# Attention stage: bank rotation of the score and max-score units, home of the transposed row maximum, and placement of the sum, reciprocal and scale work

A Trainium2 kernel in raw Bass, reviewed for correctness before it was run.

## The reference

~~~python
import numpy as np
import jax
import jax.numpy as jnp
def _softmax(x, axis=-1):
    return jax.nn.softmax(x, axis=axis)
def _gelu(x):
    return jax.nn.gelu(x, approximate=True)
def _silu(x):
    return jax.nn.silu(x)
def _sigmoid(x):
    return jax.nn.sigmoid(x)
def _layernorm(x, axis=-1, eps=1e-05):
    m = jnp.mean(x, axis=axis, keepdims=True)
    v = jnp.var(x, axis=axis, keepdims=True)
    return (x - m) / jnp.sqrt(v + eps)
def _scatter_add(tgt, idx, src, axis=0):
    return tgt.at[idx].add(src)
def _segment_sum(src, seg, n):
    return jax.ops.segment_sum(src, seg, n)
kernel_name = 'mk_prb_d1_jaxref_r2_8f7a01'
def setup_inputs(seed: int=0):
    np.random.seed(seed)
    _w = jnp.asarray
    def _L0_attn_setup():
        import jax, jax.numpy as jnp
        import numpy as np
        import math
        N_HEADS = 16
        DIM = 512
        B, S = (2, 1024)
        def _split_heads(x, n_heads):
            b, s, d = x.shape
            dh = d // n_heads
            return x.reshape(b, s, n_heads, dh).transpose(0, 2, 1, 3)
        key = jax.random.key(seed)
        ks = jax.random.split(key, 9)
        std = 0.02
        inp = {'query': jax.random.normal(ks[0], (B, S, DIM), dtype=jnp.float32), 'mask': jnp.ones((B, S), dtype=jnp.int64), 'q_w': jax.random.normal(ks[1], (DIM, DIM), dtype=jnp.float32) * std, 'q_b': jnp.zeros((DIM,), dtype=jnp.float32), 'k_w': jax.random.normal(ks[2], (DIM, DIM), dtype=jnp.float32) * std, 'k_b': jnp.zeros((DIM,), dtype=jnp.float32), 'v_w': jax.random.normal(ks[3], (DIM, DIM), dtype=jnp.float32) * std, 'v_b': jnp.zeros((DIM,), dtype=jnp.float32), 'out_w': jax.random.normal(ks[4], (DIM, DIM), dtype=jnp.float32) * std, 'out_b': jnp.zeros((DIM,), dtype=jnp.float32)}
        return inp
    _L0_attn_in = _L0_attn_setup()
    def _L0_ffn_setup():
        import jax, jax.numpy as jnp
        import numpy as np
        D_MODEL = 512
        key = jax.random.key(seed)
        k_x, k_w, k_a1, k_a2 = jax.random.split(key, 4)
        x = jax.random.normal(k_x, (4, 1024, D_MODEL), dtype=jnp.float32)
        weight = jax.random.normal(k_w, (D_MODEL, D_MODEL), dtype=jnp.float32) * 0.02
        aux_weight1 = jax.random.normal(k_a1, (D_MODEL, D_MODEL), dtype=jnp.float32) * 0.02
        aux_weight2 = jax.random.normal(k_a2, (D_MODEL, D_MODEL), dtype=jnp.float32) * 0.02
        bias = jnp.zeros((D_MODEL,), dtype=jnp.float32)
        return {'x': x, 'weight': weight, 'aux_weight1': aux_weight1, 'aux_weight2': aux_weight2, 'bias': bias}
    _L0_ffn_in = _L0_ffn_setup()
    _d = {'L0_attn_query': _L0_attn_in['query'], 'L0_attn_mask': _L0_attn_in['mask'], 'L0_attn_q_w': _L0_attn_in['q_w'], 'L0_attn_q_b': _L0_attn_in['q_b'], 'L0_attn_k_w': _L0_attn_in['k_w'], 'L0_attn_k_b': _L0_attn_in['k_b'], 'L0_attn_v_w': _L0_attn_in['v_w'], 'L0_attn_v_b': _L0_attn_in['v_b'], 'L0_attn_out_w': _L0_attn_in['out_w'], 'L0_attn_out_b': _L0_attn_in['out_b'], 'L0_ffn_weight': _L0_ffn_in['weight'], 'L0_ffn_aux_weight1': _L0_ffn_in['aux_weight1'], 'L0_ffn_aux_weight2': _L0_ffn_in['aux_weight2'], 'L0_ffn_bias': _L0_ffn_in['bias']}
    _x0 = _d['L0_attn_query']
    _d['L0_attn_query'] = jax.random.normal(jax.random.fold_in(jax.random.key(seed), 1), (4, 2048, 512), dtype=_x0.dtype)
    del _x0
    return _d
def reference(L0_attn_query, L0_attn_mask, L0_attn_q_w, L0_attn_q_b, L0_attn_k_w, L0_attn_k_b, L0_attn_v_w, L0_attn_v_b, L0_attn_out_w, L0_attn_out_b, L0_ffn_weight, L0_ffn_aux_weight1, L0_ffn_aux_weight2, L0_ffn_bias):
    def _L0_attn_ref(query, mask, q_w, q_b, k_w, k_b, v_w, v_b, out_w, out_b):
        import jax, jax.numpy as jnp
        import numpy as np
        import math
        N_HEADS = 16
        DIM = 512
        B, S = (2, 1024)
        def _split_heads(x, n_heads):
            b, s, d = x.shape
            dh = d // n_heads
            return x.reshape(b, s, n_heads, dh).transpose(0, 2, 1, 3)
        b, s, d = query.shape
        h = N_HEADS
        dh = d // h
        scale = math.sqrt(dh)
        q = _split_heads(query @ q_w.T + q_b, h) / scale
        k = _split_heads(query @ k_w.T + k_b, h)
        v = _split_heads(query @ v_w.T + v_b, h)
        scores = jnp.einsum('bhqd,bhkd->bhqk', q, k)
        attn = jax.nn.softmax(scores.astype(jnp.float32), axis=-1).astype(query.dtype)
        ctx = jnp.einsum('bhqk,bhkd->bhqd', attn, v)
        ctx = ctx.transpose(0, 2, 1, 3).reshape(b, s, d)
        out = ctx @ out_w.T + out_b
        return out
    def _L0_ffn_ref(x, weight, aux_weight1, aux_weight2, bias):
        import jax, jax.numpy as jnp
        import numpy as np
        D_MODEL = 512
        h = jnp.einsum('btc,cd->btd', x, weight)
        h = jnp.einsum('btc,cd->btd', h, aux_weight1)
        h = jnp.einsum('btc,cd->btd', h, aux_weight2)
        return jnp.tanh(h + bias)
    x = L0_attn_query
    xn = _layernorm(x, axis=-1)
    x = x + _L0_attn_ref(xn, L0_attn_mask, L0_attn_q_w, L0_attn_q_b, L0_attn_k_w, L0_attn_k_b, L0_attn_v_w, L0_attn_v_b, L0_attn_out_w, L0_attn_out_b) + _L0_ffn_ref(xn, L0_ffn_weight, L0_ffn_aux_weight1, L0_ffn_aux_weight2, L0_ffn_bias)
    return x
_drawn_inputs = setup_inputs
def setup_inputs(seed=0):
    import zlib
    import numpy as np
    out = dict(_drawn_inputs(seed))
    spreads = {'L0_attn_q_b': (0.0, 0.8),
     'L0_attn_k_b': (0.0, 2.0),
     'L0_attn_v_b': (0.0, 0.315),
     'L0_attn_out_b': (0.0, 0.1),
     'L0_ffn_bias': (0.0, 0.1)}
    factors = {'L0_attn_q_w': 8.0, 'L0_attn_k_w': 8.0, 'L0_attn_v_w': 8.0}
    for name, (base, spread) in spreads.items():
        noise = np.random.default_rng([zlib.crc32(name.encode()), seed]).standard_normal(out[name].shape)
        drawn = base * np.exp(spread * noise) if base else spread * noise
        out[name] = jnp.asarray(drawn.astype(out[name].dtype))
    for name, factor in factors.items():
        out[name] = (out[name] * factor).astype(out[name].dtype)
    return out
~~~

## The kernel before

This version passed the check below.

Parts that the change does not touch are left out, as marked.

~~~python
from contextlib import ExitStack
import concourse.bass as bass
from concourse import mybir
F32 = mybir.dt.float32
F32R = mybir.dt.float32r
ACT = mybir.ActivationFunctionType
ALU = mybir.AluOpType
AX = mybir.AxisListType
P = 128
BATCH, SEQ, DIM = 4, 2048, 512
HEADS = 16
DH = DIM // HEADS
CT = DIM // P
BLK = 512
JT = BLK // P
BLOCKS = BATCH * SEQ // BLK
TB = SEQ // BLK
EPS = 1e-5
SCALE = float(DH) ** -0.5
DMA = 16
PRIME = 16
KT = SEQ // P
QT = SEQ // P
QB = SEQ // BLK
ALL_HEADS = BATCH * HEADS
GROUP = 4
ROWS = 3 * DH
MROW = ROWS
PROBS = 8
ST_BANKS = 3
SM_BANKS = 3
UNITS = KT * QB
PER_TILE = UNITS // KT
AHEAD = 3
TURN_UNIT = PER_TILE
TURN_BANK = 0
TURN_REUSE = 6
POOL_TILES = list(range(11))
DVE_TILES = [11, 12, 13]
POOL_SUM_KT, DVE_SUM_KT = 2, 4
CUT = 6
POOL_ADDS = len(POOL_TILES) - 1
DVE_CHUNKS = QB * (len(DVE_TILES) - 1)
PACK = SEQ // P
SUM_WORK = {7: (0,), 15: (1, 2, 3, 4), 23: (5, 6, 7)}
RECIP_UNIT, SCALE_UNIT = 39, 47
assert TURN_REUSE % SM_BANKS == TURN_BANK == (TURN_UNIT - 1) % SM_BANKS
def adds_after(kt):
    return max(1, POOL_TILES.index(kt))
def chunks_after(kt):
    return QB * max(1, DVE_TILES.index(kt))
def build_weights(nc, ctx, w, dram, keep):
    with ExitStack() as own:
        sb = lambda name, shape, dt=F32: own.enter_context(nc.sbuf_tensor(name, shape, dt))
        sem = lambda name: own.enter_context(nc.semaphore(name))
        raw = {n: sb(f"raw_{n}", [P, CT, DIM]) for n in ("a1", "w", "a2", "q", "k", "v", "o")}
        a1_t, w_t, m1 = sb("a1_t", [P, CT, DIM]), sb("w_t", [P, CT, DIM]), sb("m1", [P, CT, DIM])
        o_hi, o_lo = sb("o_hi", [P, CT, DIM], F32R), sb("o_lo", [P, CT, DIM], F32R)
        bank = own.enter_context(nc.psum_tensor("w_bank", [P, 8, BLK], F32))
        loaded = {n: sem(f"loaded_{n}") for n in raw}
        ident_ready, bank_ready, high_ready, bank_free = sem("ident_ready"), sem("bank_ready"), sem("high_ready"), sem("bank_free")
        small_loaded, wo_stored = sem("small_loaded"), sem("wo_stored")
# ... lines 63 to 67 left out
        plain = {"a1": a1_t, "w": w_t, "m1": m1}
        high = lambda n: o_hi if n == "o" else keep["w_hi"][:, split.get(n, 3)]
        low = lambda n: o_lo if n == "o" else keep["w_lo"][:, split.get(n, 3)]
        first_m1 = 2 * CT
        splits = [i for i, (_, n, _) in enumerate(banks) if n not in plain]
        block = own.enter_context(nc.Block())
        @block.sync
# ... lines 75 to 82 left out
        def _(pool):
            nc.gpsimd.memset(keep["ident"][:], 0.0).then_inc(ident_ready, 1)
            nc.gpsimd.memset(keep["ones"][:], 1.0)
            nc.gpsimd.memset(keep["power"][:], -0.5)
# ... lines 87 to 90 left out
        def _(act):
            act.dma_start(keep["qk_bias"][:, 0], w["q_b"].rearrange("(g p) -> p g", p=P),
                          allow_slow_non_contiguous=True).then_inc(small_loaded, DMA)
            act.dma_start(keep["qk_bias"][:, 1], w["k_b"].rearrange("(g p) -> p g", p=P),
                          allow_slow_non_contiguous=True).then_inc(small_loaded, DMA)
            for i, n in enumerate(("v_b", "ffn_b", "o_b")):
                act.dma_start(keep["row_bias"][:, i], w[n].partition_broadcast(P)).then_inc(small_loaded, DMA)
# ... lines 98 to 103 left out
        def _(dve):
            for i, (_, n, c) in enumerate(banks):
                if n in plain:
                    dve.wait_ge(bank_ready, i + 1)
                    nc.vector.tensor_copy(plain[n][:, c], bank[:, i % 8]).then_inc(bank_free, 1)
                else:
                    dve.wait_ge(high_ready, splits.index(i) + 1)
# ... lines 111 to 113 left out
        def _(pe):
            pe.wait_ge(ident_ready, 2)
            for i, (kind, n, c) in enumerate(banks):
# ... lines 117 to 124 left out
                else:
                    left, right = (a1_t, raw["a2"]) if kind == "m1" else (w_t, m1)
                    if c == 0:
                        pe.wait_ge(bank_free, first_m1 if kind == "m1" else first_m1 + CT)
                        if kind == "m1":
                            pe.wait_ge(loaded["a2"], DMA)
                    for r in range(CT):
                        last = nc.tensor.matmul(bank[:, i % 8], left[:, r, c * P:(c + 1) * P], right[:, r],
                                                start=(r == 0), stop=(r == CT - 1))
                last.then_inc(bank_ready, 1)
def three_passes(nc, out, left_hi, left_lo, right_hi, right_lo):
    for c in range(CT):
# ... lines 137 to 139 left out
def build_project(nc, x, dram, keep):
    with ExitStack() as own:
        sb = lambda name, shape, dt=F32: own.enter_context(nc.sbuf_tensor(name, shape, dt))
        sem = lambda name: own.enter_context(nc.semaphore(name))
# ... lines 144 to 149 left out
        turned = own.enter_context(nc.psum_tensor("turned", [P, CT, BLK], F32))
        RING = 4
        proj = own.enter_context(nc.psum_tensor("proj", [P, RING, BLK], F32))
# ... lines 153 to 159 left out
        UNITS = 2 * CT + 2 * JT
# ... lines 161 to 168 left out
        def _(sp):
# ... lines 170 to 178 left out
            def body(n, par, ahead):
                for t, names in enumerate((("q_hi", "q_lo"), ("k_hi", "k_lo"))):
                    sp.wait_ge(proj_free, PRIME + n * UNITS + CT * (t + 1))
                    sp.dma_start(channels(dram[names[0]], n), qk_hi[:, t].bitcast(F32)).then_inc(qk_stored[t], DMA)
                    sp.dma_start(channels(dram[names[1]], n), qk_lo[:, t].bitcast(F32)).then_inc(qk_stored[t], DMA)
                sp.wait_ge(proj_free, PRIME + n * UNITS + 2 * CT + JT)
                sp.dma_start(tokens(dram["v"], n), v_out[:]).then_inc(v_stored, DMA)
                sp.wait_ge(y_ready, n * JT + JT)
# ... lines 187 to 199 left out
        def _(pool):
# ... lines 201 to 203 left out
            def body(n, par, ahead):
                if ahead:
                    deviation(n + 1, 1 - par)
                for j in range(JT):
                    pool.wait_ge(tanh_ready, n * JT + j + 1)
                    nc.gpsimd.tensor_tensor(y_out[:, j], y_out[:, j], x_in[:, par, j], ALU.add).then_inc(half_y, 1)
                    pool.wait_ge(half_y, n * JT + j + 1)
                    nc.gpsimd.tensor_tensor(y_out[:, j], y_out[:, j], keep["row_bias"][:, 2], ALU.add).then_inc(y_ready, 1)
            deviation(0, 0)
            pairs(pool, body, True)
        @block.scalar
        def _(act):
            act.sem_inc(hi_ready, PRIME)
            def turn_high(n, par):
                for c in range(CT):
                    act.wait_ge(turned_ready, n * CT + c + 1)
                    nc.scalar.activation(xt_hi[:, par, c], turned[:, c], ACT.Copy).then_inc(xt_hi_ready, 1)
            def body(n, par, ahead):
                for t in range(2):
                    act.wait_ge(qk_stored[t], PRIME + n * (2 * DMA))
                    for g in range(CT):
                        u = t * CT + g
                        act.wait_ge(proj_ready, n * UNITS + u + 1)
                        nc.scalar.activation(qk_hi[:, t, g], proj[:, u % RING], ACT.Identity,
                                             bias=keep["qk_bias"][:, t, g:g + 1]).then_inc(hi_ready, 1)
                if ahead:
                    turn_high(n + 1, 1 - par)
                for j in range(JT):
                    act.wait_ge(proj_free, PRIME + n * UNITS + 2 * CT + JT + j + 1)
                    nc.scalar.activation(y_out[:, j], y_out[:, j], ACT.Tanh).then_inc(tanh_ready, 1)
            turn_high(0, 0)
            pairs(act, body, True)
        @block.vector
        def _(dve):
            dve.sem_inc(proj_free, PRIME)
            dve.sem_inc(xn_ready, PRIME)
            def moments(n, par):
                dve.wait_ge(x_loaded[par], PRIME + DMA * (n // 2 + 1))
                for j in range(JT):
                    last = nc.vector.bn_stats(stats[:, j], x_in[:, par, j])
                last.then_inc(stats_ready, 1)
            def aggregate(n):
                for j in range(JT):
                    last = nc.vector.bn_aggr(mean_var[:, j], stats[:, j])
                last.then_inc(mean_ready, 1)
                dve.wait_ge(mean_ready, n + 1)
                nc.vector.tensor_scalar(rstd[:], mean_var[:, :, 1], EPS, None, ALU.add).then_inc(var_ready, 1)
            def normalize(n, par):
                dve.wait_ge(rstd_ready, n + 1)
                for j in range(JT):
                    last = nc.vector.tensor_scalar(xn[:, j], x_in[:, par, j], mean_var[:, j, 0:1], rstd[:, j:j + 1],
                                                   ALU.subtract, ALU.mult)
                last.then_inc(xn_ready, 1)
            def turn_low(n, par):
                for c in range(CT):
# ... lines 259 to 261 left out
            def body(n, par, ahead):
# ... lines 263 to 277 left out
                for j in range(JT):
                    if j == 0:
                        dve.wait_ge(v_stored, PRIME + n * DMA)
                    u = 2 * CT + j
                    dve.wait_ge(proj_ready, n * UNITS + u + 1)
                    nc.vector.tensor_tensor(v_out[:, j], proj[:, u % RING], keep["row_bias"][:, 0],
                                            ALU.add).then_inc(proj_free, 1)
                for j in range(JT):
                    if j == 0:
                        dve.wait_ge(y_stored, PRIME + n * DMA)
                    u = 2 * CT + JT + j
                    dve.wait_ge(proj_ready, n * UNITS + u + 1)
                    nc.vector.tensor_tensor(y_out[:, j], proj[:, u % RING], keep["row_bias"][:, 1],
                                            ALU.add).then_inc(proj_free, 1)
            moments(0, 0)
            dve.wait_ge(stats_ready, 1)
# ... lines 294 to 298 left out
        def _(pe):
            w_hi, w_lo = keep["w_hi"], keep["w_lo"]
            def turn(n, par):
                pe.wait_ge(xn_ready, PRIME + n + 1)
                for c in range(CT):
                    for j in range(JT):
                        last = nc.tensor.transpose(turned[:, c, j * P:(j + 1) * P], xn[:, j, c * P:(c + 1) * P],
                                                   keep["ident"][:])
                    last.then_inc(turned_ready, 1)
            def body(n, par, ahead):
                pe.wait_ge(xt_lo_ready, n * CT + CT)
                x_hi = lambda c: xt_hi[:, par, c]
                x_lo = lambda c: xt_lo[:, par, c]
                for u in range(2 * CT):
                    t, g = divmod(u, CT)
                    pe.wait_ge(proj_free, PRIME + n * UNITS + u - RING + 1)
                    three_passes(nc, proj[:, u % RING], lambda c: w_hi[:, t, c, g * P:(g + 1) * P],
                                 lambda c: w_lo[:, t, c, g * P:(g + 1) * P], x_hi, x_lo).then_inc(proj_ready, 1)
                if ahead:
                    turn(n + 1, 1 - par)
                for u in range(2 * CT, UNITS):
                    t, j = divmod(u - 2 * CT, JT)
                    pe.wait_ge(proj_free, PRIME + n * UNITS + u - RING + 1)
                    three_passes(nc, proj[:, u % RING], lambda c: x_hi(c)[:, j * P:(j + 1) * P],
                                 lambda c: x_lo(c)[:, j * P:(j + 1) * P], lambda c: w_hi[:, 2 + t, c],
# ... lines 324 to 326 left out
def build_attend(nc, dram, out):
    with ExitStack() as own:
        sb = lambda name, shape, dt=F32: own.enter_context(nc.sbuf_tensor(name, shape, dt))
        ps = lambda name, shape: own.enter_context(nc.psum_tensor(name, shape, F32))
        sem = lambda name: own.enter_context(nc.semaphore(name))
# ... lines 332 to 351 left out
        scores_ready, probs_ready, tile_used = sem("scores_ready"), sem("probs_ready"), sem("tile_used")
        max_scores_ready, max_scores_read = sem("max_scores_ready"), sem("max_scores_read")
        row_max_ready, turned_ready, max_row_ready = sem("row_max_ready"), sem("max_turned"), sem("max_row_ready")
        pool_added, sums_ready, recip_ready, context_ready = sem("pool_added"), sem("sums_ready"), sem("recip_ready"), sem("context_ready")
        pv_copied, sums_copied, dve_added = sem("pv_copied"), sem("sums_copied"), sem("dve_added")
        sums_stored, sums_loaded, ratio_stored, ratio_loaded = sem("sums_stored"), sem("sums_loaded"), sem("ratio_stored"), sem("ratio_loaded")
        context_stored = [sem("context_stored0"), sem("context_stored1")]
        wo_hi, wo_lo = sb("wo_hi_sb", [P, CT, DIM], F32R), sb("wo_lo_sb", [P, CT, DIM], F32R)
        tiled = lambda t: t[:].rearrange("p (c t) -> p c t", c=CT)
        ctx_in = [tiled(q_st[0]).bitcast(F32), tiled(k_st[0]).bitcast(F32)]
        y_in = [tiled(pool_sum[0]), tiled(q_st[3]).bitcast(F32)]
        ctx_hi, ctx_lo = [tiled(q_st[2]), tiled(q_st[1])], [tiled(k_st[2]), tiled(k_st[1])]
        res = [tiled(probs[DVE_TILES[0] % PROBS]), tiled(probs[DVE_TILES[1] % PROBS])]
        out_banks = [sm_bank[:, 0], sm_bank[:, 1], sm_bank[:, 2], st_bank[:, 0]]
        assert len(out_banks) == JT and BLK == DIM
        w_loaded = sem("wo_loaded")
        ctx_loaded, y_loaded = [sem("ctx_loaded0"), sem("ctx_loaded1")], [sem("y_loaded0"), sem("y_loaded1")]
        hi_ready, lo_ready, bank_ready, res_ready = sem("ctx_hi_ready"), sem("ctx_lo_ready"), sem("out_bank_ready"), sem("res_ready")
        stored = [sem("stored0"), sem("stored1")]
        HEAD_DMAS = 7
        CTX_DMAS = QB
        def heads(eng, body):
            with eng.Fori(0, ALL_HEADS // GROUP - 1) as i:
                after = eng.snap(i + 1)
                for r in range(GROUP):
                    body(i * GROUP + r, r, GROUP, after * GROUP + (r + 1 - GROUP))
            for r in range(GROUP):
                body(ALL_HEADS - GROUP + r, r, GROUP - 1 - r, ALL_HEADS - GROUP + r + 1)
        def block_pairs(eng, body):
            with eng.Fori(1, BLOCKS // 2 - 1) as i:
                for par in range(2):
                    body(i * 2 + par, par, True)
            for par in range(2):
                body(BLOCKS - 2 + par, par, False)
        def read_before(u):
            return u - 2 if u else 0
        assert ST_BANKS == SM_BANKS == 3
        block = own.enter_context(nc.Block())
        @block.sync
        def _(sp):
            for s in (*head_loaded, *row_loaded, *context_stored, *stored):
                sp.sem_inc(s, PRIME)
            def load(h, r):
                rows = lambda t: dram[t][bass.ds(h * DH, DH), :]
                for i, t in enumerate(("q_hi", "q_lo", "q_hi")):
                    sp.dma_start(q_st[r][i * DH:(i + 1) * DH, :].bitcast(F32), rows(t)).then_inc(head_loaded[r], DMA)
                for i, t in enumerate(("k_hi", "k_hi", "k_lo")):
                    sp.dma_start(k_st[r][i * DH:(i + 1) * DH, :].bitcast(F32), rows(t)).then_inc(head_loaded[r], DMA)
                v_rows = dram["v"][bass.ds((h // HEADS) * SEQ, SEQ), bass.ds((h % HEADS) * DH, DH)]
                sp.dma_start(v_sb[r][:], v_rows.rearrange("(t p) d -> p t d", p=P)).then_inc(head_loaded[r], DMA)
            def load_row(h, r):
                sp.wait_ge(max_row_ready, h + 1)
                sp.dma_start(q_st[r][MROW:MROW + 1, :].bitcast(F32), max_row[:].bitcast(F32)).then_inc(row_loaded[r], DMA)
            def spread_ratios(h, r):
                sp.wait_ge(sums_copied, PRIME + h + 1)
                sp.dma_start(dram["sums"][r % 2:r % 2 + 1, :].rearrange("o (q t) -> (o q) t", q=QB),
                             sum_copy[r % 2][0:P:DH, :]).then_inc(sums_stored, DMA)
                sp.wait_ge(sums_stored, h * DMA + DMA)
# ... lines 410 to 414 left out
                sp.wait_ge(ratio_stored, h * DMA + DMA)
                for q in range(QB):
                    row = dram["ratio"][r % 2:r % 2 + 1, q * BLK:(q + 1) * BLK]
                    sp.dma_start(ratio[q * DH:(q + 1) * DH, :], row.broadcast_to([DH, BLK])).then_inc(ratio_loaded, DMA)
# ... lines 419 to 435 left out
            load_row(1, 1)
            def body(h, r, more, following):
                if more >= 2:
                    load_row(following + 1, (r + 2) % GROUP)
# ... lines 440 to 460 left out
            for s in context_stored:
                sp.wait_ge(s, PRIME + CTX_DMAS * DMA * ALL_HEADS // 2)
            def output(n, par, ahead):
                if ahead:
# ... lines 465 to 473 left out
        def _(pool):
            pool.sem_inc(pool_added, PRIME)
            nc.gpsimd.memset(ident[:], 0.0).then_inc(ident_zero, 1)
            nc.gpsimd.memset(ones[:], 1.0).then_inc(consts_ready, 1)
            pool.wait_ge(ident_zero, 1)
            nc.gpsimd.affine_select(out=ident[:], in_=ident[:], compare_op=ALU.not_equal, fill=1.0, base=0,
                                    pattern=[[-1, P]], channel_multiplier=1).then_inc(consts_ready, 1)
            def body(h, r, more, following):
                total = pool_sum[r % 2]
                for i, kt in enumerate(POOL_TILES[1:]):
                    if i == 0:
                        pool.wait_ge(sums_ready, PRIME + h - 1)
                    pool.wait_ge(probs_ready, PRIME + h * (KT * QB) + QB * (kt + 1))
                    if i == 0:
                        one = probs[POOL_TILES[0] % PROBS]
                    else:
                        pool.wait_ge(pool_added, PRIME + h * POOL_ADDS + i)
                        one = total
                    nc.gpsimd.tensor_tensor(total[:], one[:], probs[kt % PROBS][:], ALU.add).then_inc(pool_added, 1)
            heads(pool, body)
        @block.scalar
        def _(act):
            for s in (probs_ready, pv_copied, sums_copied):
                act.sem_inc(s, PRIME)
            def exps(h, kt):
                for q in range(QB):
                    if q == 0:
                        act.wait_ge(tile_used, PRIME + h * KT + kt - PROBS + 1)
                        old, back = ((kt - PROBS), 0) if kt >= PROBS else (kt - PROBS + KT, 1)
                        if old in POOL_TILES:
                            act.wait_ge(pool_added, PRIME + h * POOL_ADDS - back * POOL_ADDS + adds_after(old))
                        if old in DVE_TILES:
                            act.wait_ge(dve_added, PRIME + h * DVE_CHUNKS - back * DVE_CHUNKS + chunks_after(old))
                    act.wait_ge(scores_ready, h * (KT * QB) + kt * QB + q + 1)
                    nc.scalar.activation(probs[kt % PROBS][:, q * BLK:(q + 1) * BLK],
                                         st_bank[:, (kt * QB + q) % ST_BANKS], ACT.Exp,
                                         scale=SCALE).then_inc(probs_ready, 1)
            def copy_bank(h, r, bank, copies, ready, value, copied):
                act.wait_ge(ready, value)
                act.wait_ge(context_ready, PRIME + h - 1)
                nc.scalar.activation(copies[r % 2][:], bank[:], ACT.Copy).then_inc(copied, 1)
            def high(n, par):
                act.wait_ge(ctx_loaded[par], (n // 2) * DMA + DMA)
                act.wait_ge(res_ready, PRIME + n * JT - JT)
                nc.scalar.activation(ctx_hi[par], ctx_in[par], ACT.Copy).then_inc(hi_ready, 1)
            for kt in range(CUT):
                exps(0, kt)
            def body(h, r, more, following):
                for kt in range(CUT, KT):
                    exps(h, kt)
                if more == 0:
                    act.wait_ge(context_ready, PRIME + h)
                    high(0, 0)
                for kt in range(CUT):
                    if more:
                        exps(h + 1, kt)
                    if kt == 0:
                        copy_bank(h, r, pv_bank, pv_copy, tile_used, PRIME + h * KT + KT, pv_copied)
                        if more == 0:
                            high(1, 1)
                    if kt == DVE_SUM_KT:
                        copy_bank(h, r, sum_bank, sum_copy, sums_ready, PRIME + h + 1, sums_copied)
            heads(act, body)
            for n in range(2, 4):
                high(n, n % 2)
            block_pairs(act, lambda n, par, ahead: high(n + 2, par) if ahead else None)
        @block.vector
        def _(dve):
            dve.sem_inc(max_scores_read, PRIME)
            dve.sem_inc(context_ready, PRIME)
            dve.sem_inc(res_ready, PRIME)
            dve.sem_inc(row_max_ready, PRIME)
            for r in range(GROUP):
                nc.vector.memset(k_st[r][MROW:MROW + 1, :].bitcast(F32), 1.0).then_inc(consts_ready, 1)
            def negate(s):
                dve.wait_ge(turned_ready, s + 1)
                nc.vector.tensor_scalar(max_row[:], sm_bank[0:QT, TURN_BANK, 0:P], -1.0, None,
                                        ALU.mult).then_inc(max_row_ready, 1)
            def work(kind, n, h, r):
                if kind == "add":
                    i, q = divmod(n, QB)
                    cols = slice(q * BLK, (q + 1) * BLK)
                    kt = DVE_TILES[i + 1]
                    if n == 0:
                        dve.wait_ge(sums_ready, PRIME + h)
                    if q == 0:
                        dve.wait_ge(probs_ready, PRIME + h * UNITS + QB * (kt + 1))
                    if i and q == 0:
                        dve.wait_ge(dve_added, PRIME + h * DVE_CHUNKS + i * QB)
                    one = probs[DVE_TILES[0] % PROBS] if i == 0 else dve_sum
                    nc.vector.tensor_tensor(dve_sum[:, cols], one[:, cols], probs[kt % PROBS][:, cols],
                                            ALU.add).then_inc(dve_added, 1)
                elif kind == "recip":
                    dve.wait_ge(sums_loaded, h * DMA + DMA)
                    nc.vector.reciprocal(ratio_col[:], sums_col[:]).then_inc(recip_ready, 1)
                else:
                    dve.wait_ge(ratio_loaded, h * (QB * DMA) + QB * DMA)
                    dve.wait_ge(context_stored[r % 2], PRIME + (h // 2) * (CTX_DMAS * DMA))
                    nc.vector.tensor_tensor(ctx_out[r % 2][:], pv_copy[r % 2][:], ratio[:],
                                            ALU.mult).then_inc(context_ready, 1)
            def maxima(s, r, units=True, old=True, mid=True, new=True):
                for k in range(UNITS):
                    if k == TURN_UNIT and new:
                        negate(s - 1)
                    if units:
                        if k == 0:
                            dve.wait_ge(row_max_ready, PRIME + s)
                        dve.wait_ge(max_scores_ready, s * UNITS + k + 1)
                        nc.vector.tensor_reduce(part_max[:, k:k + 1], sm_bank[:, k % SM_BANKS], AX.X,
                                                ALU.max).then_inc(max_scores_read, 1)
                    if mid:
                        for n in SUM_WORK.get(k, ()):
                            work("add", n, s - 2, (r - 2) % GROUP)
                    if old and k == RECIP_UNIT:
                        work("recip", 0, s - 3, (r - 3) % GROUP)
                    if old and k == SCALE_UNIT:
                        work("scale", 0, s - 3, (r - 3) % GROUP)
                if units:
                    dve.wait_ge(max_scores_read, PRIME + s * UNITS + UNITS)
                    nc.vector.tensor_reduce(row_max[:], part_max[:].rearrange("p (q b) -> p q b", b=QB), AX.X,
                                            ALU.max).then_inc(row_max_ready, 1)
            dve.sem_inc(dve_added, PRIME)
            maxima(0, 0, old=False, mid=False, new=False)
            maxima(1, 1, old=False, mid=False)
            maxima(2, 2, old=False)
            def body(h, r, more, following):
                if more == 0:
                    low(0, 0)
                    low(1, 1)
                    dve.wait_ge(tile_used, PRIME + h * KT + KT)
                    results(0, 0)
                    work("recip", 0, h, r)
                    low(2, 0)
                    results(1, 1)
                    work("scale", 0, h, r)
                else:
                    maxima(following + 2, (r + 3) % GROUP, units=more >= 3, mid=more >= 1, new=more >= 2)
            def low(n, par):
                dve.wait_ge(hi_ready, n + 1)
                nc.vector.tensor_tensor(ctx_lo[par], ctx_in[par], ctx_hi[par].bitcast(F32),
                                        ALU.subtract).then_inc(lo_ready, 1)
            def results(n, par):
                dve.wait_ge(y_loaded[par], (n // 2) * DMA + DMA)
                dve.wait_ge(stored[par], PRIME + (n // 2) * DMA)
                for j in range(JT):
                    dve.wait_ge(bank_ready, n * JT + j + 1)
                    nc.vector.tensor_tensor(res[par][:, j], out_banks[j], y_in[par][:, j],
                                            ALU.add).then_inc(res_ready, 1)
            heads(dve, body)
            def output(n, par, ahead):
                if ahead or par == 0:
                    low(n + 1, 1 - par)
                results(n, par)
            block_pairs(dve, output)
        @block.tensor
        def _(pe):
            pe.sem_inc(tile_used, PRIME)
            pe.sem_inc(sums_ready, PRIME)
            pe.wait_ge(consts_ready, 2 + GROUP)
            def max_scores(s, r, k):
                q, b = divmod(k, QB)
                if k == 0:
                    pe.wait_ge(head_loaded[r], PRIME + (s // GROUP) * (HEAD_DMAS * DMA) + HEAD_DMAS * DMA)
                if k == TURN_REUSE and not (isinstance(s, int) and s == 0):
                    pe.wait_ge(max_row_ready, s)
                pe.wait_ge(max_scores_read, PRIME + s * UNITS + read_before(k))
                nc.tensor.matmul(sm_bank[:, k % SM_BANKS], q_st[r][0:ROWS, q * P:(q + 1) * P],
                                 k_st[r][0:ROWS, b * BLK:(b + 1) * BLK], start=True,
                                 stop=True).then_inc(max_scores_ready, 1)
            def scores(h, r, kt, q):
                u = kt * QB + q
                if u == 0:
                    pe.wait_ge(row_loaded[r], PRIME + (h // GROUP) * DMA + DMA)
                pe.wait_ge(probs_ready, PRIME + h * UNITS + read_before(u))
                nc.tensor.matmul(st_bank[:, u % ST_BANKS], k_st[r][0:ROWS + 1, kt * P:(kt + 1) * P],
                                 q_st[r][0:ROWS + 1, q * BLK:(q + 1) * BLK], start=True,
                                 stop=True).then_inc(scores_ready, 1)
            def spread(bank, left, right, start, stop):
                for q in range(QB):
                    last = nc.tensor.matmul(bank[q * DH:(q + 1) * DH, :], left, right[:, q * BLK:(q + 1) * BLK],
                                            start=start, stop=stop)
                return last
            def use(h, r, kt):
                if kt == 0:
                    pe.wait_ge(pv_copied, PRIME + h)
                pe.wait_ge(probs_ready, PRIME + h * (KT * QB) + QB * (kt + 1))
                tile = probs[kt % PROBS]
                last = spread(pv_bank, v_sb[r][:, kt], tile, kt == 0, kt == KT - 1)
                if kt in direct:
                    if kt == direct[0]:
                        pe.wait_ge(sums_copied, PRIME + h)
                    last = spread(sum_bank, ones[:], tile, kt == direct[0], False)
                last.then_inc(tile_used, 1)
            def add_partial(h, r, kt):
                if kt == POOL_SUM_KT:
                    pe.wait_ge(pool_added, PRIME + h * POOL_ADDS + POOL_ADDS)
                    spread(sum_bank, ones[:], pool_sum[r % 2], False, False)
                if kt == DVE_SUM_KT:
                    pe.wait_ge(dve_added, PRIME + h * DVE_CHUNKS + DVE_CHUNKS)
                    spread(sum_bank, ones[:], dve_sum, False, True).then_inc(sums_ready, 1)
            direct = [kt for kt in range(KT) if kt not in POOL_TILES + DVE_TILES]
            def turn_max(s, followed):
                pe.wait_ge(row_max_ready, PRIME + s + 1)
                if followed:
                    pe.wait_ge(max_scores_read, PRIME + (s + 1) * UNITS + TURN_UNIT)
                nc.tensor.transpose(sm_bank[0:QT, TURN_BANK, 0:P], row_max[:], ident[:]).then_inc(turned_ready, 1)
            def step(h, r, kt, following, more, done):
                if kt < KT - AHEAD:
                    s, ahead, k0 = following, 1, PER_TILE * (kt + AHEAD)
                else:
                    s, ahead, k0 = following + 1, 2, PER_TILE * (kt - KT + AHEAD)
                for q in range(QB):
                    if more >= ahead:
                        max_scores(s, (r + ahead) % GROUP, k0 + q)
                    elif q == ST_BANKS:
                        for tile in done:
                            use(*tile)
                        done = ()
                    scores(h, r, kt, q)
                for tile in done:
                    use(*tile)
                if kt == KT - AHEAD and more >= 1:
                    turn_max(following, more >= 2)
            def before(h, r, kt):
                return ((h, r, kt - 2), (h, r, kt - 1)) if kt % 2 == 0 else ()
            for k in range(UNITS):
                max_scores(0, 0, k)
            for k in range(TURN_UNIT):
                max_scores(1, 1, k)
            turn_max(0, True)
            for k in range(TURN_UNIT, AHEAD * PER_TILE):
                max_scores(1, 1, k)
            for kt in range(CUT):
                step(0, 0, kt, 1, 2, before(0, 0, kt) if kt else ())
            def body(h, r, more, following):
                r1 = (r + 1) % GROUP
                for kt in range(CUT, KT):
                    step(h, r, kt, following, more, before(h, r, kt))
                for kt in range(CUT):
                    done = before(following, r1, kt) if kt else before(h, r, KT)
                    if more >= 1:
                        step(following, r1, kt, following + 1, more - 1, done)
                    elif kt == 0:
                        for tile in done:
                            use(*tile)
                    if more >= 1:
                        add_partial(h, r, kt)
            def output(n, par, ahead):
                pe.wait_ge(lo_ready, n + 1)
                for j in range(JT):
                    pe.wait_ge(res_ready, PRIME + n * JT + j - JT + 1)
                    three_passes(nc, out_banks[j], lambda c: ctx_hi[par][:, c, j * P:(j + 1) * P],
                                 lambda c: ctx_lo[par][:, c, j * P:(j + 1) * P], lambda c: wo_hi[:, c],
                                 lambda c: wo_lo[:, c]).then_inc(bank_ready, 1)
            heads(pe, body)
            pe.wait_ge(w_loaded, 2 * DMA)
            pe.wait_ge(max_row_ready, ALL_HEADS)
            output(0, 0, True)
            for kt in (POOL_SUM_KT, DVE_SUM_KT):
                add_partial(ALL_HEADS - 1, (ALL_HEADS - 1) % GROUP, kt)
            output(1, 1, True)
            block_pairs(pe, output)
def build_program(nc, x, w, out):
    x, out = x.flatten_outer_dims(), out.flatten_outer_dims()
    scratch = lambda name, shape: nc.dram_tensor(name, shape, F32, kind="Internal").ap()
# ... lines 739 to 742 left out
    with ExitStack() as ctx:
        sb = lambda name, shape, dt=F32: ctx.enter_context(nc.sbuf_tensor(name, shape, dt))
        keep = {
            "ident": sb("ident", [P, P]), "ones": sb("ones", [P, DH]), "power": sb("power", [P, JT]),
            "qk_bias": sb("qk_bias", [P, 2, CT]), "row_bias": sb("row_bias", [P, 3, DIM]),
            "w_hi": sb("w_hi", [P, 4, CT, DIM], F32R), "w_lo": sb("w_lo", [P, 4, CT, DIM], F32R),
# ... lines 749 to 752 left out
_NAMES = {
# ... lines 754 to 757 left out
def kernel(**inputs):
# ... lines 759 to 763 left out
    for short, name in _NAMES.items():
        a = np.ascontiguousarray(inputs[name])
        arrays[f"in_{short}"] = a
        given[short] = nc.dram_tensor(f"in_{short}", a.shape, mybir.dt.from_np(a.dtype), kind="ExternalInput").ap()
    x = given.pop("x")
    out = nc.dram_tensor("out_0", x.shape, F32, kind="ExternalOutput").ap()
# ... lines 770 to 773 left out
~~~

## The change

The three-bank rotation is replaced by one that runs forward for half a head and backward for the other half, so that no head boundary forces a bank to be reused at once. The transposed row maximum moves out of the max-score banks into the idle window of `sum_bank`, which frees the max-score stream from waiting on the turn. VectorE's partial-sum chunks are spread one at a time over the units, and the reciprocal and scale run earlier. The tensor engine consumes one probability tile per step instead of two every second step.

~~~diff
--- before.py
+++ after.py
@@ -32,20 +32,23 @@
 UNITS = KT * QB
 PER_TILE = UNITS // KT
 AHEAD = 3
 TURN_UNIT = PER_TILE
-TURN_BANK = 0
-TURN_REUSE = 6
 POOL_TILES = list(range(11))
 DVE_TILES = [11, 12, 13]
-POOL_SUM_KT, DVE_SUM_KT = 2, 4
+POOL_SUM_KT, DVE_SUM_KT = 2, 5
 CUT = 6
 POOL_ADDS = len(POOL_TILES) - 1
 DVE_CHUNKS = QB * (len(DVE_TILES) - 1)
 PACK = SEQ // P
-SUM_WORK = {7: (0,), 15: (1, 2, 3, 4), 23: (5, 6, 7)}
-RECIP_UNIT, SCALE_UNIT = 39, 47
-assert TURN_REUSE % SM_BANKS == TURN_BANK == (TURN_UNIT - 1) % SM_BANKS
+SUM_WORK = {8: 0, 10: 1, 12: 2, 14: 3, 20: 4, 22: 5, 24: 6, 28: 7}
+RECIP_UNIT, SCALE_UNIT = 16, 34
+def place(u):
+    return u % 3 if u < UNITS // 2 else (UNITS - 2 - u) % 3
+def read_before(u):
+    return next(v for v in range(u - 1, u - UNITS, -1) if place(v % UNITS) == place(u)) + 1
+assert UNITS == 64 and ST_BANKS == SM_BANKS == 3
+assert min(u + 1 - read_before(u) for u in range(UNITS)) == 2
 def adds_after(kt):
     return max(1, POOL_TILES.index(kt))
 def chunks_after(kt):
     return QB * max(1, DVE_TILES.index(kt))
@@ -382,11 +385,8 @@
                 for par in range(2):
                     body(i * 2 + par, par, True)
             for par in range(2):
                 body(BLOCKS - 2 + par, par, False)
-        def read_before(u):
-            return u - 2 if u else 0
-        assert ST_BANKS == SM_BANKS == 3
         block = own.enter_context(nc.Block())
         @block.sync
         def _(sp):
             for s in (*head_loaded, *row_loaded, *context_stored, *stored):
@@ -505,9 +505,9 @@
                         if old in DVE_TILES:
                             act.wait_ge(dve_added, PRIME + h * DVE_CHUNKS - back * DVE_CHUNKS + chunks_after(old))
                     act.wait_ge(scores_ready, h * (KT * QB) + kt * QB + q + 1)
                     nc.scalar.activation(probs[kt % PROBS][:, q * BLK:(q + 1) * BLK],
-                                         st_bank[:, (kt * QB + q) % ST_BANKS], ACT.Exp,
+                                         st_bank[:, place(kt * QB + q)], ACT.Exp,
                                          scale=SCALE).then_inc(probs_ready, 1)
             def copy_bank(h, r, bank, copies, ready, value, copied):
                 act.wait_ge(ready, value)
                 act.wait_ge(context_ready, PRIME + h - 1)
@@ -546,9 +546,9 @@
             for r in range(GROUP):
                 nc.vector.memset(k_st[r][MROW:MROW + 1, :].bitcast(F32), 1.0).then_inc(consts_ready, 1)
             def negate(s):
                 dve.wait_ge(turned_ready, s + 1)
-                nc.vector.tensor_scalar(max_row[:], sm_bank[0:QT, TURN_BANK, 0:P], -1.0, None,
+                nc.vector.tensor_scalar(max_row[:], sum_bank[0:QT, 0:P], -1.0, None,
                                         ALU.mult).then_inc(max_row_ready, 1)
             def work(kind, n, h, r):
                 if kind == "add":
                     i, q = divmod(n, QB)
@@ -578,13 +578,12 @@
                     if units:
                         if k == 0:
                             dve.wait_ge(row_max_ready, PRIME + s)
                         dve.wait_ge(max_scores_ready, s * UNITS + k + 1)
-                        nc.vector.tensor_reduce(part_max[:, k:k + 1], sm_bank[:, k % SM_BANKS], AX.X,
+                        nc.vector.tensor_reduce(part_max[:, k:k + 1], sm_bank[:, place(k)], AX.X,
                                                 ALU.max).then_inc(max_scores_read, 1)
-                    if mid:
-                        for n in SUM_WORK.get(k, ()):
-                            work("add", n, s - 2, (r - 2) % GROUP)
+                    if mid and k in SUM_WORK:
+                        work("add", SUM_WORK[k], s - 2, (r - 2) % GROUP)
                     if old and k == RECIP_UNIT:
                         work("recip", 0, s - 3, (r - 3) % GROUP)
                     if old and k == SCALE_UNIT:
                         work("scale", 0, s - 3, (r - 3) % GROUP)
@@ -633,20 +632,18 @@
             def max_scores(s, r, k):
                 q, b = divmod(k, QB)
                 if k == 0:
                     pe.wait_ge(head_loaded[r], PRIME + (s // GROUP) * (HEAD_DMAS * DMA) + HEAD_DMAS * DMA)
-                if k == TURN_REUSE and not (isinstance(s, int) and s == 0):
-                    pe.wait_ge(max_row_ready, s)
                 pe.wait_ge(max_scores_read, PRIME + s * UNITS + read_before(k))
-                nc.tensor.matmul(sm_bank[:, k % SM_BANKS], q_st[r][0:ROWS, q * P:(q + 1) * P],
+                nc.tensor.matmul(sm_bank[:, place(k)], q_st[r][0:ROWS, q * P:(q + 1) * P],
                                  k_st[r][0:ROWS, b * BLK:(b + 1) * BLK], start=True,
                                  stop=True).then_inc(max_scores_ready, 1)
             def scores(h, r, kt, q):
                 u = kt * QB + q
                 if u == 0:
                     pe.wait_ge(row_loaded[r], PRIME + (h // GROUP) * DMA + DMA)
                 pe.wait_ge(probs_ready, PRIME + h * UNITS + read_before(u))
-                nc.tensor.matmul(st_bank[:, u % ST_BANKS], k_st[r][0:ROWS + 1, kt * P:(kt + 1) * P],
+                nc.tensor.matmul(st_bank[:, place(u)], k_st[r][0:ROWS + 1, kt * P:(kt + 1) * P],
                                  q_st[r][0:ROWS + 1, q * BLK:(q + 1) * BLK], start=True,
                                  stop=True).then_inc(scores_ready, 1)
             def spread(bank, left, right, start, stop):
                 for q in range(QB):
@@ -660,9 +657,12 @@
                 tile = probs[kt % PROBS]
                 last = spread(pv_bank, v_sb[r][:, kt], tile, kt == 0, kt == KT - 1)
                 if kt in direct:
                     if kt == direct[0]:
-                        pe.wait_ge(sums_copied, PRIME + h)
+                        final = isinstance(h, int) and h == ALL_HEADS - 1
+                        pe.wait_ge(max_row_ready, h + 1 if final else h + 2)
+                        if final:
+                            pe.wait_ge(sums_copied, PRIME + h)
                     last = spread(sum_bank, ones[:], tile, kt == direct[0], False)
                 last.then_inc(tile_used, 1)
             def add_partial(h, r, kt):
                 if kt == POOL_SUM_KT:
@@ -671,52 +671,47 @@
                 if kt == DVE_SUM_KT:
                     pe.wait_ge(dve_added, PRIME + h * DVE_CHUNKS + DVE_CHUNKS)
                     spread(sum_bank, ones[:], dve_sum, False, True).then_inc(sums_ready, 1)
             direct = [kt for kt in range(KT) if kt not in POOL_TILES + DVE_TILES]
-            def turn_max(s, followed):
+            def turn_max(s):
                 pe.wait_ge(row_max_ready, PRIME + s + 1)
-                if followed:
-                    pe.wait_ge(max_scores_read, PRIME + (s + 1) * UNITS + TURN_UNIT)
-                nc.tensor.transpose(sm_bank[0:QT, TURN_BANK, 0:P], row_max[:], ident[:]).then_inc(turned_ready, 1)
-            def step(h, r, kt, following, more, done):
+                pe.wait_ge(sums_copied, PRIME + s - 1)
+                nc.tensor.transpose(sum_bank[0:QT, 0:P], row_max[:], ident[:]).then_inc(turned_ready, 1)
+            def step(h, r, kt, following, more, last):
                 if kt < KT - AHEAD:
                     s, ahead, k0 = following, 1, PER_TILE * (kt + AHEAD)
                 else:
                     s, ahead, k0 = following + 1, 2, PER_TILE * (kt - KT + AHEAD)
                 for q in range(QB):
                     if more >= ahead:
                         max_scores(s, (r + ahead) % GROUP, k0 + q)
-                    elif q == ST_BANKS:
-                        for tile in done:
-                            use(*tile)
-                        done = ()
+                    elif q == ST_BANKS and last:
+                        use(*last)
+                        last = None
                     scores(h, r, kt, q)
-                for tile in done:
-                    use(*tile)
+                if last:
+                    use(*last)
                 if kt == KT - AHEAD and more >= 1:
-                    turn_max(following, more >= 2)
-            def before(h, r, kt):
-                return ((h, r, kt - 2), (h, r, kt - 1)) if kt % 2 == 0 else ()
+                    turn_max(following)
             for k in range(UNITS):
                 max_scores(0, 0, k)
             for k in range(TURN_UNIT):
                 max_scores(1, 1, k)
-            turn_max(0, True)
+            turn_max(0)
             for k in range(TURN_UNIT, AHEAD * PER_TILE):
                 max_scores(1, 1, k)
             for kt in range(CUT):
-                step(0, 0, kt, 1, 2, before(0, 0, kt) if kt else ())
+                step(0, 0, kt, 1, 2, (0, 0, kt - 1) if kt else None)
             def body(h, r, more, following):
                 r1 = (r + 1) % GROUP
                 for kt in range(CUT, KT):
-                    step(h, r, kt, following, more, before(h, r, kt))
+                    step(h, r, kt, following, more, (h, r, kt - 1))
                 for kt in range(CUT):
-                    done = before(following, r1, kt) if kt else before(h, r, KT)
+                    last = (following, r1, kt - 1) if kt else (h, r, KT - 1)
                     if more >= 1:
-                        step(following, r1, kt, following + 1, more - 1, done)
+                        step(following, r1, kt, following + 1, more - 1, last)
                     elif kt == 0:
-                        for tile in done:
-                            use(*tile)
+                        use(*last)
                     if more >= 1:
                         add_partial(h, r, kt)
             def output(n, par, ahead):
                 pe.wait_ge(lo_ready, n + 1)
~~~

## The check

The check is the build for the chip, then a run in the instruction-level simulator with its race detector on. The run must end, and the outputs must be finite and agree with the reference within bounds. The ways it can end:

A. it passes
B. a data race: two accesses to the same memory (SBUF, PSUM or DRAM) that nothing orders, a PSUM bank conflict among them
C. a semaphore race: a wait that different increments can meet, or an increment or clear that is not ordered with a wait and can change what the wait sees
D. deadlock or hang: instructions wait on each other for ever, whether the build finds the cycle, the simulator stops, or the run times out
E. NaN or inf turns up in an output or on the way
F. wrong values: finite, but they differ from the reference by more than the check allows
G. a read of memory that was never written or still holds another tile's data, or an access out of bounds
H. the build refuses the kernel: no space, an operand or instruction that the hardware rules do not allow, or a check of the builder such as low-precision accumulation
I. the chip stops the program with an error

## The review, before the run

**Bank rotation.**
- `place` gives …29:2, 30:0, 31:1, 32:0, 33:2, 34:1 at the fold, and 61:1, 62:0, 63:2, then 0:0, 1:1, 2:2 at the wrap.
- The distances to the previous user are 2 (units 0 and 32), 4 (units 1 and 33) and otherwise 3, so the assert on 2 holds.
- `read_before` is the previous user plus one. Unit 0 needs `s*64 - 1` reads (unit 62 of the head before), unit 1 needs `s*64 - 2`, and unit 2 needs `s*64`.
- At head 0 the smallest wait is PRIME - 2, which the priming covers.
- Writer and reader use the same map in `max_scores`/`maxima` and in `scores`/`exps`.

**sum_bank, the riskiest place.** Three engines now share it: PE transpose, DVE `negate`, PE sums, ACT copy.
- ACT's copy of head h-1 comes before the turn of h+1. `turn_max(h+1)` waits `sums_copied` at PRIME + h, which means h copies.
- The turn of h+1 comes before `negate(h+1)` through `turned_ready`.
- `negate(h+1)` comes before the start of head h's sums. `use(h, r, 14)` waits `max_row_ready` at h+2.
- Head 63 has no following turn. It waits 64 and `sums_copied` at PRIME + 63, and `h` is a Python int there, so `final` is true. In the Fori, `h` is an expression and the other branch holds.
- Accumulation is open from `use(h, r, 14)` in step (h,15) until `add_partial` after step (h+1,5). The next turn is in step (h+1,13), outside that span.
- Turn 0 and turn 1 have no sums between them. PE has waited `row_loaded[0]` by then, and SP loads that row only after `max_row_ready` reaches 1.
- The transpose touches quadrant 0. The Trainium skill's PSUM page says a start matmul clears the bits over its bank and quadrants, and all four `spread` calls of tile 14 start, so nothing stale is added.

**Removed waits.** The `TURN_REUSE` wait and the `followed` wait guarded only the old home in `sm_bank`. The output stage reuses `sm_bank` after `turn_max(63)`, whose `row_max_ready` follows a wait on all 4096 reads. `st_bank[:, 0]` is covered by `use(63, r, 15)` waiting for every exp.

**Deadlock by trip.**
- Unit k of `maxima(h+2)` is issued in step (h, 13 + k/4) for k < 12, and in step (h+1, k/4 - 3) afterwards.
- Chunks 0–3 (k = 8–14) end in step (h+1,0). `exps(h+1,3)` and `exps(h+1,4)` need four chunks.
- Chunk 7 (k = 28) follows a matmul of step (h+1,4). `exps(h+1,5)` and the `add_partial` after step (h+1,5) need eight. This is why `DVE_SUM_KT` is 5, and it stays inside `CUT`.
- ACT waits for those sums only after `exps(h+1,5)`. PE needs no later exp to reach that `add_partial`.
- The reciprocal of head h-1 at k = 16 now stands before chunks 4–7 of head h. It needs the copy made at (h,5) and SP past `load_row(h+1)`, which `negate(h+1)` at k = 4 releases. Neither depends on the delayed chunks.
- The scale at k = 34 needs only that reciprocal and the DMAs. It still precedes the next head's reciprocal, so `ratio` is not overwritten early.
- `use(62, r, 14)` waits `max_row_ready` 64. The turn is already issued, and `maxima(64)` without units reaches `negate(63)` with no other wait.

**Counts.** `use` runs once per tile, 0–4, 5–14 and 15, so `tile_used` still rises by 16 per head and in order. `SUM_WORK` names 0–7 once each, so `dve_added` rises by 8. Chunk 4 still waits for chunks 0–3 before it reads `dve_sum`.

**Other buffers.**
- `row_max` is rewritten only after `negate(s-1)` saw the turn.
- `max_row` is rewritten only after PE saw `row_loaded` of the head before.
- Probability slots are freed by the same counters.

**Shapes and numerics.** `sum_bank[0:QT, 0:P]` has the same 16 × 128 fp32 shape as the old target. The arithmetic is unchanged.

The least trusted place is the left-out part of SP's `body` between `load_row` and `spread_ratios`, since the reciprocal now waits on it earlier. Any wait there on head h's slot is already met by step (h+1,0).

Chances: A 87%, B 5%, C 1%, D 4%, E 0.5%, F 1%, G 0.5%, H 0.5%, I 0.5%.

Forecast: A.

## The result

The version passed the check.

## Which parts matter

Each of these was run through the same check:

- the change without its part at lines 648 to 664 (from `nc.tensor.matmul(st_bank[:, u % ST_BANKS], k_st[r][0:ROWS + 1, kt * P:`) of the kernel before: failed with a data race ("PsumBankConflict: PSUM bank conflict (core 0): Activation READ(st_bank) and the earlier PE WRITE(st_bank) both use PSUM bank 0, partitions 0-31, and nothing orders them: the earlier instruction is PE instruction #3629 and engine Activation is only synchronized with PE instructions through #3627. Two engines may not access one 2048-byte PSUM bank within the same 32-partition quadrant at the same time, reads included and whether or not their bytes overlap (here partitions 0-127 on PE and 0-127 on Activation): the bank is one single-ported RAM per partition")

## Why

The version passed. What holds it together lies in three places, and one further run bears on the first.

**One map on both sides of a score bank.** TensorE writes `st_bank[:, place(u)]` and ScalarE reads `st_bank[:, place(kt * QB + q)]`. TensorE's wait, `PRIME + h * UNITS + read_before(u)`, is computed from the same map.

The change without lines 648 to 664 leaves the writer on `u % ST_BANKS`. It failed with a PSUM bank conflict between an Activation read and a PE write of `st_bank`, bank 0.

The two maps agree up to unit 31 and part at the fold:
- `place(32)` is (64 - 2 - 32) % 3 = 0, while 32 % 3 = 2.
- Unit 33 with the old map writes bank 0.
- Its wait asks for only `read_before(33)` = 30 exps, because the previous user under `place` is unit 29.

So the matmul of unit 33 may run while the exp of unit 32 reads bank 0. This fits the message, but the trip of #3629 is not counted out here. The same mismatch would also feed exps the wrong scores.

`sm_bank` is arranged the same way in `max_scores` and `maxima`. No run breaks that pair.

**The new home of the row maximum.** `sum_bank` is handed on in a chain:
1. ScalarE's copy of head h-1 comes before the turn of h+1, by `pe.wait_ge(sums_copied, PRIME + s - 1)`.
2. The turn comes before VectorE's read, by `turned_ready`.
3. That read comes before the sums of head h, by `pe.wait_ge(max_row_ready, h + 1 if final else h + 2)`.

Link 3 bears most weight at head 62. There `more` is 1, so step (62, 15) issues no `max_scores`. At earlier heads unit 11 of head h+2 already waits for 9 reads, and VectorE issues `negate(h+1)` before its read of unit 4. Had head 62 kept the old `sums_copied` wait, nothing would order `negate(63)` before the sums of tile 14 overwrite the bank. That is not run alone.

The run above removed this wait together with the `st_bank` write, and its message names only `st_bank`. It therefore does not show what dropping the wait alone would do.

**Chunks spread over the units.** `exps(h+1, 5)` reuses the slot of tile 13 and needs all eight chunks. Chunk 7 stands after unit 28 of head h+2, which step (h+1, 4) issues.

In step (h+1, 5) the matmul of score unit 23 waits for 21 exps, which includes the first exp of tile 5. Units 32 to 35 are issued before that matmul and unit 36 after it. A chunk 7 placed at 36 would close a cycle: TensorE at score unit 23, before it issues unit 36, would wait for ScalarE; ScalarE would wait for the chunk; VectorE, at unit 36 and before the chunk, would wait for TensorE. Not run. At 28 the order is safe.

**Not settled.** The other parts were not left out one by one: the moved reciprocal, the one-tile-per-step `use`, and the `turn_max` wait rest on reading and on the single pass. Part of SP's `body` is left out, so its order is confirmed only by the pass.

## On a chip

The run says nothing measured about time, so whether the new rotation and spread work are faster is open; nothing shown settles it. The Trainium skill's page "ScalarE: Activation LUTs" gives `exp` a loose error budget (400 ULP, up to 165 measured on trn2 for inputs in [1,2)).

## The review in hindsight

The forecast was right. The step that decided it was listing the users of each bank and then noting that "Writer and reader use the same map" in `scores`/`exps`. The run without one side of that map failed with just the conflict that this check rules out. The chain over `sum_bank`, including the separate look at `use(62, r, 14)`, was worked out with real counts, and the pass agrees with it.

One reason given is too strong. After saying that the `add_partial` after step (h+1,5) needs eight chunks, the review wrote "This is why `DVE_SUM_KT` is 5". Step (h+1, 4) issues units 28 to 31 before any `add_partial` that follows it, so chunk 7 could also be reached with the value 4. The 5 leaves more room before TensorE has to wait. It is not needed to avoid a deadlock by this count (not run). The forecast did not depend on it.

The place it trusted least, the left-out part of SP's `body`, gave no trouble in the run.

## What to carry to other kernels

When a bank rotation changes, check that the writer's index, the reader's index and the wait's threshold all come from one map, and test the first unit where the old and new maps differ. In the run above, which also put back the old `sums_copied` wait, a writer left on the old map gave an unordered read and write in one bank. The Trainium skill's page "PSUM — Partial Sum Buffer" says that two engines on the same bank and quadrant at the same time collide even on different bytes, so order them by bank, not by address.
